# A change to a kernel

A Trainium2 kernel in raw Bass for eight cores. Each change is traced through the code before it is run; then its result is given, and at the end why.

## The inputs

From the reference program:

~~~python
kernel_name = 'mk_seq_preln_d1_jaxref_2048_41bc7e'
def setup_inputs(seed: int = 0):
    np.random.seed(seed)
    _w = jnp.asarray
    def _L0_attn_setup():
        import jax, jax.numpy as jnp
        import numpy as np
        B, S, DIM = (2, 2048, 2048)
        H, HD = (16, 128)
        WIN = 512
        ROPE_BASE = 10000.0
        INIT_STD = 0.02
        def _rope(x, cos, sin):
            x1 = x[..., 0::2]
            x2 = x[..., 1::2]
            c = cos[None, None]
            s = sin[None, None]
            r1 = x1 * c - x2 * s
            r2 = x1 * s + x2 * c
            return jnp.stack([r1, r2], axis=-1).reshape(x.shape)
        key = jax.random.key(seed)
        ks = jax.random.split(key, 5)
        x = jax.random.normal(ks[0], (B, S, DIM), dtype=jnp.float32)
        Wq = jax.random.normal(ks[1], (DIM, DIM), dtype=jnp.float32) * INIT_STD
        Wk = jax.random.normal(ks[2], (DIM, DIM), dtype=jnp.float32) * INIT_STD
        Wv = jax.random.normal(ks[3], (DIM, DIM), dtype=jnp.float32) * INIT_STD
        Wo = jax.random.normal(ks[4], (DIM, DIM), dtype=jnp.float32) * INIT_STD
        return {'x': x, 'Wq': Wq, 'Wk': Wk, 'Wv': Wv, 'Wo': Wo}
    _L0_attn_in = _L0_attn_setup()
    def _L0_ffn_setup():
        import jax, jax.numpy as jnp
        import numpy as np
        key = jax.random.key(seed)
        k1, k2, k3, k4, k5 = jax.random.split(key, 5)
        B, L, H, N = (2, 2048, 2048, 8192)
        x = jax.random.normal(k1, (B, L, H), dtype=jnp.float32)
        W0 = jax.random.normal(k2, (N, H), dtype=jnp.float32) * (1.0 / np.sqrt(H))
        bias0 = jax.random.normal(k3, (N,), dtype=jnp.float32) * 0.02
        W1 = jax.random.normal(k4, (H, N), dtype=jnp.float32) * (1.0 / np.sqrt(N))
        bias1 = jax.random.normal(k5, (H,), dtype=jnp.float32) * 0.02
        return {'x': x, 'W0': W0, 'bias0': bias0, 'W1': W1, 'bias1': bias1}
    _L0_ffn_in = _L0_ffn_setup()
    _d = {
        "L0_attn_x": _L0_attn_in["x"],
        "L0_attn_Wq": _L0_attn_in["Wq"],
        "L0_attn_Wk": _L0_attn_in["Wk"],
        "L0_attn_Wv": _L0_attn_in["Wv"],
        "L0_attn_Wo": _L0_attn_in["Wo"],
        "L0_ffn_W0": _L0_ffn_in["W0"],
        "L0_ffn_bias0": _L0_ffn_in["bias0"],
        "L0_ffn_W1": _L0_ffn_in["W1"],
        "L0_ffn_bias1": _L0_ffn_in["bias1"],
    }
    _x0 = _d["L0_attn_x"]
    _d["L0_attn_x"] = jax.random.normal(jax.random.fold_in(jax.random.key(seed), 1), (2, 8192, 2048), dtype=_x0.dtype)
    del _x0
    return _d
~~~

## The kernel

This version passes the check below. Parts that the changes do not touch are left out, as marked.

~~~python
import numpy as np
import ml_dtypes
from contextlib import ExitStack
import concourse.bass as bass
import concourse.mybir as mybir
from concourse.bass_utils import run_bass_kernel_spmd
F32 = mybir.dt.float32
F16 = mybir.dt.float16
BF16 = mybir.dt.bfloat16
AF = mybir.ActivationFunctionType
OP = mybir.AluOpType
AX = mybir.AxisListType
BF = ml_dtypes.bfloat16
B, S, D, H, HD, WIN = 2, 8192, 2048, 16, 128, 512
TOWN = 2048
CTX = TOWN + WIN
NI = D // 128
NT0 = CTX // 128
DFF = 8192
SCALE = float(HD) ** -0.5
NEGM = -1.0e9
EPS = 1e-5
DMA_SCRATCH = 16384
NPROJ = 224
NWO = 64
NQ = 4 * (NPROJ + NWO)
NSTEP = 256
NGRP = 64
NPAIR = 72
def item(i):
    u, r = divmod(i, 28)
    if r < 4:
        return u, 0, "kkvv"[r], r % 2
    b, r = divmod(r - 4, 6)
    return u, b + 1, "kkqqvv"[r], r % 2
def pair_of(i):
    u, r = divmod(i, 28)
    if r < 4:
        return 9 * u
    b, r = divmod(r - 4, 6)
    return 9 * u + 1 + 2 * b + r // 2
def step(s):
    u, r = divmod(s, 32)
    return u, 1 + r // 8, (r // 4) % 2, r % 4
def table(keys):
    t = {}
    for n, q in keys:
        t.setdefault(q, []).append(n)
    return t
S_KEY = [44 + (7 * s) // 2 + max(0, 16 - s // 4) for s in range(NSTEP)]
T_KEY = [k + 6 for k in S_KEY]
G_KEY = [T_KEY[4 * g + 3] + 2 for g in range(NGRP)]
V_KEY = [k + 4 for k in G_KEY]
PAIR_LAST = [i for i in range(NPROJ) if item(i)[2] != "v" and item(i)[3] == 1]
R_KEY = [4 * i + 10 for i in PAIR_LAST]
NTWO = 12
TR_KEY = ([-20, -15, -10, -5] + [4 * t for t in range(8)]
          + [32, 37, 42, 47, 52, 58, 64, 70])
TR_GAP = [0] * NTWO + [3] * (NT0 - NTWO)
def wq(t):
    return 4 * NPROJ + 16 * t
L2T_ITEM = [max(4 * t + 12, 20 + 2 * t) for t in range(8)]
L2T_KEY = [4 * (NPROJ + w) for w in L2T_ITEM]
T_S = table(enumerate(S_KEY))
T_T = table(enumerate(T_KEY))
T_G = table(enumerate(G_KEY))
T_V = table(enumerate(V_KEY))
T_M = table((s, k + 1) for s, k in enumerate(S_KEY))
T_X = table((s, k + 2) for s, k in enumerate(S_KEY))
T_N = table((s, k + 3) for s, k in enumerate(S_KEY))
T_C = table((s, k + 1) for s, k in enumerate(T_KEY))
T_O = table((g, k + 2) for g, k in enumerate(V_KEY))
T_OST = table((g, k + 3) for g, k in enumerate(V_KEY))
T_EV = table((i, 4 * i + 4) for i in range(NPROJ))
T_SW = table((r, 4 * i + 5) for r, i in enumerate(PAIR_LAST))
T_RM = table(enumerate(R_KEY))
T_RA = table((r, k + 1) for r, k in enumerate(R_KEY))
T_TR = [table((t, k + r * TR_GAP[t]) for t, k in enumerate(TR_KEY))
        for r in range(2)]
T_TE = [table((t, k + (2 if t < NTWO else 1 + 3 * r))
              for t, k in enumerate(TR_KEY)) for r in range(2)]
T_ST = table((t, k - 5) for t, k in enumerate(TR_KEY))
T_NM = table((t, k - 4) for t, k in enumerate(TR_KEY))
T_LN = table((t, k - 3) for t, k in enumerate(TR_KEY))
T_YA = table((w, 4 * (NPROJ + w) + 4) for w in range(NWO))
T_YS = table((w, 4 * (NPROJ + w) + 5) for w in range(NWO))
T_NM2 = table((t, wq(t) + 22) for t in range(16))
T_LN2 = table((t, wq(t) + 23) for t in range(16))
T_YST = table((t, wq(t) + 20) for t in range(16))
T_LST = table((t, wq(t) + 27) for t in range(16))
T_XL = table((t, max(wq(t) - 28, 0 if t == 0 else 4 * NPROJ + 1))
             for t in range(16))
T_LL = table((t, max(wq(t) + 28, L2T_KEY[t] - 12 if t < 2 else
                     L2T_KEY[t - 2] + 4)) for t in range(8))
T_L2T = table(enumerate(L2T_KEY))
T_L2E = table((t, k + 1) for t, k in enumerate(L2T_KEY))
T_TSUM = table([(0, L2T_KEY[7] + 4)])
Q0, Q1 = -26, NQ + 32
F2U = []
def visits(op, group, p0, p1):
    F2U.extend((op, t, p0, p1 - p0) for t in group)
GA, GB = (0, 1, 2, 3), (4, 5, 6, 7)
for _op, (_g, _h) in enumerate(((GA, GB), (GB, GA))):
    _o = 32 * _op
    for (_a, _b), _v in zip(((0, 6), (6, 12), (12, 20), (20, 26)), range(4)):
        visits(_op, _g, _o + _a, _o + _b)
        visits(_op, _h, _o + 8 * _v, _o + 8 * _v + 8)
    visits(_op, _g, _o + 26, _o + 32)
NU1, NU2 = 64, len(F2U)
NPOS = 64
F2_FIRST = [min(u for u, (o, t, p, n) in enumerate(F2U) if p <= q < p + n)
            for q in range(NPOS)]
F2_LAST = [max(u for u, (o, t, p, n) in enumerate(F2U) if p <= q < p + n)
           for q in range(NPOS)]
F2_T0 = {(o, t): min(u for u, x in enumerate(F2U) if x[:2] == (o, t))
         for o in range(2) for t in range(8)}
F2_T1 = {(o, t): max(u for u, x in enumerate(F2U) if x[:2] == (o, t))
         for o in range(2) for t in range(8)}
F2_ORD = {x: n for n, x in enumerate(sorted(F2_T1, key=lambda x: F2_T1[x]))}
NW1 = 12
W1_LOAD, W1S_MID = {}, {4: [8], 5: [9], 6: [10], 7: [11]}
_u = 0
for _q in range(NW1, NPOS):
    _u = max(min(_u + 1, F2_FIRST[_q] - 4), F2_LAST[_q - NW1])
    W1_LOAD.setdefault(_u, []).append(_q)
    W1S_MID.setdefault(min(_u + 2, F2_FIRST[_q] - 1), []).append(_q)
Y_ADD, Y_NEXT = {}, {}
for _op in range(2):
    for _t in range(8):
        _vis = [u for u, x in enumerate(F2U) if x[:2] == (_op, _t)]
        _v = _t % 3
        Y_ADD.setdefault(_vis[_v] + 1, []).append((_op, _t))
        Y_NEXT[_op, _t] = _vis[_v + 1]
def build_nc():
    nc = bass.Bass("TRN2", target_bir_lowering=False,
                   dynamic_dma_scratch_size=DMA_SCRATCH)
    def dram_in(name, shape, dtype=F32):
        return nc.dram_tensor(name, shape, dtype, kind="ExternalInput").ap()
    def dram_tmp(name, shape, dtype):
        return nc.dram_tensor(name, shape, dtype, kind="Internal").ap()
# ... lines 141 to 147 left out
    cc_in = dram_in("cc", [128, CTX], F16)
    ss_in = dram_in("ss", [128, CTX], F16)
    mrow_in = dram_in("mrow", [1, 128], BF16)
    one_in = dram_in("one", [1, 32], BF16)
# ... lines 152 to 159 left out
    out = nc.dram_tensor("out", [TOWN, D], F32, kind="ExternalOutput").ap()
    FB = (nc.sbuf_base + 31) // 32 * 32
    def at(name, shape, dt, off):
        return nc.alloc_sbuf_tensor_at(name, shape, dt, offset=FB + off)
# ... lines 164 to 166 left out
    xb = [at(f"xb{j}", [128, D], F32, 106496 + 8192 * j) for j in range(3)]
    kr = [at(f"kr{b}", [128, 1024], F16, 131072 + 2048 * b) for b in range(5)]
    vr = [at(f"vr{b}", [128, 1024], F16, 141312 + 2048 * b) for b in range(5)]
    qr = [at(f"qr{b}", [128, 1024], F16, 151552 + 2048 * b) for b in range(4)]
    ccs = at("ccs", [128, CTX], F16, 159744)
    sss = at("sss", [128, CTX], F16, 164864)
    pb = [at(f"pb{j}", [128, 512], F16, 169984 + 1024 * j) for j in range(4)]
    pt = [at(f"pt{j}", [128, 2048], F16, 174080 + 4096 * j) for j in range(2)]
    ptb = [at(f"ptb{j}", [128, 512], F16, 182272 + 1024 * j) for j in range(2)]
    ost = [at(f"ost{j}", [128, 512], F16, 184320 + 1024 * j) for j in range(4)]
    eb = [at(f"er{j}", [128, 1024], F16, 190464 + 2048 * j) for j in range(3)]
    es = [at(f"es{j}", [128, 1024], F16, 196608 + 2048 * j) for j in range(3)]
    lnb = [at(f"lnb{j}", [128, D], F16, 202752 + 4096 * j) for j in range(2)]
    wo = [at(f"wo{c}", [128, 8192], F16, 16384 * c) for c in range(4)]
    oT = [at("oT0", [128, 8192], F16, 81920), at("oT1", [128, 8192], F16, 114688)]
    yb = [at(f"yb{j}", [128, D], F32, o) for j, o in
          enumerate((98304, 106496, 65536, 73728))]
    xop = [at("xop0", [128, 7 * 4096], F16, 131072),
           at("xop1", [128, 7 * 4096], F16, 0)]
    w0r = [at(f"w0r{j}", [128, 16 * 512], F16, 81920 + 16384 * j)
           for j in range(3)]
    w0s = [at("w0s0", [128, 3 * 1024], F16, 196608),
           at("w0s1", [128, 3 * 1024], F16, 57344)]
    ts1 = at("ts1", [128, 512], F32, 63488)
    tac = at("tac", [128, 512], F32, 65536)
    tcc = at("tcc", [128, 512], F32, 67584)
    gst = [at("gst0", [128, 4 * 640], F16, 69632),
           at("gst1", [128, 4 * 640], F16, 202752)]
    l2b = [at(f"l2b{j}", [128, D], F16, 188416 + j * 4096) for j in range(2)]
    b1t = at("b1t", [128, 1024], F32, 73728)
    aq = [at(f"aq{j}", [128, 8 * 640], F16, o)
          for j, o in enumerate((120832, 77824, 88064))]
    asum = [[at(f"as{j}{i}", [128, 1024], F16, 188416 + 4096 * j + 2048 * i)
             for i in range(2)] for j in range(2)]
    w1s = [at(f"w1s{j}", [128, 7 * 512], F16, o) for j, o in enumerate(
        [131072 + 7168 * j for j in range(8)] + [98304, 105472, 196608, 203776])]
    ebuf = [at(f"eb{j}", [128, 2048], F32, 8192 * (j - 1) if j else 112640)
            for j in range(8)]
    qa = [at(f"qa{j}", [128, 512], F32, 57344 + 2048 * j) for j in range(8)]
    idh = at("idh_s", [128, 128], F16, 210944)
    mgt = at("mgt_s", [128, 128], F16, 211200)
    mle = at("mle_s", [128, 128], F16, 211456)
    pm = at("pm_s", [128, 128], mybir.dt.uint8, 211712)
    mrow = at("mrow_s", [1, 128], BF16, 211840)
    one = at("one_s", [1, 32], BF16, 212096)
    bias0_s = at("bias0_s", [128, 64], F32, 212160)
    stats = at("stats", [128, 48], F32, 212416)
    sm = at("sm", [128, 28], F32, 212608)
    aggr, rstd, nmr = sm[:, 0:4], sm[:, 4:6], sm[:, 6:8]
    rstdl, nmean, eps_t = sm[:, 8:10], sm[:, 10:12], sm[:, 12:13]
    sums, nmax, rec = sm[:, 16:20], sm[:, 20:24], sm[:, 24:28]
    ctx = ExitStack()
    with ctx:
        pk = ctx.enter_context(nc.psum_tensor("pk", [128, 3072], F32))
        ptr = [ctx.enter_context(nc.psum_tensor(f"ptr{j}", [128, 1024], F16))
               for j in range(2)]
        fs = {n: ctx.enter_context(nc.semaphore(n)) for n in (
            "sCst", "sRec", "sEps", "sTab", "sMsk", "sBn", "sAg", "sRs", "sNm", "sLn", "sTr",
            "sTe0", "sTe1", "sItem", "sEv", "sRm", "sRope", "sS", "sPc",
            "sMax", "sExp", "sNorm", "sT", "sPTc", "sG", "sPV", "sO", "sYe",
            "sL2T", "sXeD", "sXeA", "sXt", "sB0", "sW0S", "sF1P", "sF1E",
            "sF1A", "sGsum", "sGst0", "sGst1", "sAS", "sW1S", "sF2P",
            "sF2E", "sB1L", "sFin")}
        def sems(name, n):
            return [ctx.enter_context(nc.semaphore(f"{name}{j}"))
                    for j in range(n)]
        sX, sXp = sems("sX", 3), sems("sXp", 3)
        sWK, sWV, sWQ = sems("sWK", 2), sems("sWV", 2), sems("sWQ", 2)
        sSw, sOst, sOT, sWo = sems("sSw", 3), sems("sOst", 4), sems("sOT", 2), sems("sWo", 4)
        sXw, sYs, sLs, sLL = sems("sXw", 4), sems("sYs", 4), sems("sLs", 2), sems("sLL", 2)
        sW0L, sW1L, sA = sems("sW0L", 3), sems("sW1L", NW1), sems("sA", 3)
        sY, sOut = sems("sY", 8), sems("sOut", 8)
        def sc_bank(s):
            return pk[:, (s % 2) * 512:(s % 2) * 512 + 512]
        def dg_part(s):
            return pk[:, 1024 + (s % 4) * 128:1024 + (s % 4) * 128 + 128]
        def pj_bank(i):
            c = (3, 5)[i % 2] * 512
            return pk[:, c:c + 512]
        pv_bank = pk[:, 2048:2560]
        def tr_bank(t, r):
            return ptr[1 if r == 1 and t < NTWO else 0]
        def pe_transpose(tn, t, r):
            if r == 0:
                tn.wait_ge(fs["sLn"], t + 1)
                if t == 0:
                    tn.wait_ge(fs["sCst"], 16)
            if t < NTWO:
                if t >= 1:
                    tn.wait_ge(fs["sTe1" if r else "sTe0"], t)
            elif r == 1:
                tn.wait_ge(fs["sTe0"], t + 1)
            else:
                tn.wait_ge(fs["sTe0"], t)
                tn.wait_ge(fs["sTe1"], t)
            ins = None
            for j in range(8):
                ins = tn.transpose(
                    tr_bank(t, r)[:, j * 128:(j + 1) * 128],
                    lnb[t % 2][:, (8 * r + j) * 128:(8 * r + j + 1) * 128],
                    idh[:])
            ins.then_inc(fs["sTr"], 1)
        def pe_proj(tn, i, q):
            u, b, kind, half = item(i)
            w = wb[u % 2]["kvq".index(kind)]
            if q == 0:
                if i >= 2:
                    tn.wait_ge(fs["sEv"], i - 1)
                if half == 0 and b <= 1:
                    ws = {"k": sWK, "v": sWV, "q": sWQ}[kind]
                    if (b == 0) == (kind != "q"):
                        tn.wait_ge(ws[u % 2], 64 * (u // 2 + 1))
                if u == 0:
                    tn.wait_ge(fs["sTe0"], 4 * b + 4)
                    tn.wait_ge(fs["sTe1"], 4 * b + 4)
            bank = pj_bank(i)
            ins = None
            if kind == "v":
                tt, k0 = divmod(q, 2)
                tok = (2 * half + tt) * 128
                for k in range(8 * k0, 8 * k0 + 8):
                    ins = tn.matmul(
                        bank[:, tt * 256:(tt + 1) * 256],
                        ln1T[b][:, k * 512 + tok:k * 512 + tok + 128],
                        w[:, k * 256:(k + 1) * 256],
                        start=(k == 0), stop=(k == 15))
            else:
                for k in range(4 * q, 4 * q + 4):
                    c = k * 256 + half * 128
# ... lines 296 to 300 left out
        def pe_wo(tn, w, q):
            t, c = divmod(w, 4)
            b = t // 4
            if q == 0:
                if w < 2:
                    tn.wait_ge(fs["sEv"], NPROJ + w - 1)
                else:
                    tn.wait_ge(fs["sYe"], w - 1)
                if w < 4:
                    tn.wait_ge(sWo[c], 16)
                if w % 16 == 0:
                    tn.wait_ge(sOT[b % 2], 32 * (b // 2 + 1))
            bank = pj_bank(NPROJ + w)
            ins = None
# ... lines 315 to 321 left out
        def pe_scores(tn, s):
# ... lines 323 to 330 left out
            bank = sc_bank(s)
            q = qr[b - 1][:, h * 512 + qc * 128:h * 512 + (qc + 1) * 128]
            n1 = 512 - 128 * qc
            k0, k1 = h * 512 + qc * 128, h * 512
            if b == 1:
                tn.matmul(bank[:, 0:n1], mrow[:, :],
                          one[:, :].unsqueeze(1).broadcast_to([1, n1 // 32, 32]),
                          start=True, stop=False)
            tn.matmul(bank[:, 0:n1], q, kr[b - 1][:, k0:k0 + n1],
                      start=(b > 1), stop=True)
            if qc > 0:
                tn.matmul(bank[:, n1:512], q, kr[b][:, k1:k1 + 128 * qc],
                          start=True, stop=True)
            if s >= 1:
                tn.wait_ge(fs["sPc"], s)
            tn.matmul(dg_part(s), q, kr[b][:, k0:k0 + 128],
                      start=True, stop=True).then_inc(fs["sS"], 1)
        def pe_ptrans(tn, s):
            tn.wait_ge(fs["sNorm"], s + 1)
            if s >= 1:
                tn.wait_ge(fs["sPTc"], s)
            ins = None
            for j in range(4):
                c = (s % 2) * 512 + j * 128
                ins = tn.transpose(ptr[1][:, c:c + 128],
                                   pb[s % 4][:, j * 128:(j + 1) * 128], idh[:])
            ins.then_inc(fs["sT"], 1)
        def pe_pv(tn, g):
# ... lines 359 to 362 left out
            if h == 0:
                tn.wait_ge(fs["sEv"], 28 * u + 6 * b + 4)
            ins = None
            for qc in range(4):
# ... lines 367 to 379 left out
        def act_rstd(sc, n):
            j = n % 2
            sc.wait_ge(fs["sNm"], n + 1)
            sc.activation(rstdl[:, j:j + 1], aggr[:, 2 * j + 1:2 * j + 2],
                          AF.Ln, bias=eps_t).then_inc(fs["sRs"], 1)
            sc.wait_ge(fs["sRs"], 3 * n + 1)
            sc.activation(rstd[:, j:j + 1], rstdl[:, j:j + 1], AF.Exp,
                          scale=-0.5).then_inc(fs["sRs"], 1)
            sc.wait_ge(fs["sRs"], 3 * n + 2)
            sc.activation(nmr[:, j:j + 1], nmean[:, j:j + 1], AF.Identity,
                          scale=rstd[:, j:j + 1]).then_inc(fs["sRs"], 1)
            sc.wait_ge(fs["sRs"], 3 * n + 3)
        def act_norm(sc, t):
            act_rstd(sc, t)
            if t >= 2:
                sc.wait_ge(fs["sTr"], 2 * t - 2)
            sc.activation(lnb[t % 2][:], xb[t % 3][:], AF.Identity,
                          scale=rstd[:, t % 2:t % 2 + 1],
                          bias=nmr[:, t % 2:t % 2 + 1]).then_inc(fs["sLn"], 1)
        def ln1_dst(t, r):
            b, j = divmod(t, 4)
            return ln1T[b][:, :].rearrange("p (k c) -> p k c", k=16)[
                :, 8 * r:8 * r + 8, j * 128:(j + 1) * 128]
        def act_tevac(sc, t):
            sc.wait_ge(fs["sTr"], 2 * t + 2)
            sc.copy(ln1_dst(t, 1), tr_bank(t, 1)[:, :].rearrange(
                "p (k c) -> p k c", k=8)).then_inc(fs["sTe1"], 1)
        def act_item(sc, i):
            u, b, kind, half = item(i)
            sc.wait_ge(fs["sItem"], i + 1)
            if kind == "v":
                if u >= 1:
                    sc.wait_ge(fs["sPV"], 8 * (u - 1) + min(2 * b + 2, 8))
                dst = vr[b][:, half * 512:(half + 1) * 512]
                sc.copy(dst, pj_bank(i)).then_inc(fs["sEv"], 1)
            else:
                r = pair_of(i)
                if r >= 3:
                    sc.wait_ge(fs["sRope"], r - 2)
                dst = eb[r % 3][:, half * 512:(half + 1) * 512]
                sc.activation(dst, pj_bank(i), AF.Copy,
                              scale=SCALE if kind == "q" else 1.0
                              ).then_inc(fs["sEv"], 1)
        def act_exp(sc, s):
            sc.wait_ge(fs["sMax"], s + 1)
            if s >= 4:
                sc.wait_ge(fs["sT"], s - 3)
            j = s % 4
            sc.activation(pb[j][:], sc_bank(s), AF.Exp,
                          bias=nmax[:, j:j + 1], accum_out=sums[:, j:j + 1]
                          ).then_inc(fs["sExp"], 1)
        def act_ptcopy(sc, s):
            g, qc = divmod(s, 4)
            sc.wait_ge(fs["sT"], s + 1)
            if qc == 0 and g >= 2:
                sc.wait_ge(fs["sPV"], g - 1)
            sc.copy(pt[g % 2][:, qc * 512:(qc + 1) * 512],
                    ptr[1][:, (s % 2) * 512:(s % 2) * 512 + 512]
                    ).then_inc(fs["sPTc"], 1)
        def act_out(sc, g):
            sc.wait_ge(fs["sPV"], g + 1)
            if g >= 4:
                sc.wait_ge(sOst[g % 4], 16 * (g // 4))
            sc.copy(ost[g % 4][:], pv_bank).then_inc(fs["sO"], 1)
        def act_norm2(sc, t):
            act_rstd(sc, NT0 + t)
            if t >= 2:
                sc.wait_ge(sLs[t % 2], 16 * (t // 2))
            sc.activation(lnb[t % 2][:], yb[t % 4][:], AF.Identity,
                          scale=rstd[:, t % 2:t % 2 + 1],
                          bias=nmr[:, t % 2:t % 2 + 1]).then_inc(fs["sLn"], 1)
        def dve_stats(v, n, k, src):
            if k == 0 and n >= 2:
                v.wait_ge(fs["sLn"], n - 1)
            c = (n % 2) * 24 + k * 6
            v.bn_stats(stats[:, c:c + 6], src).then_inc(fs["sBn"], 1)
        def dve_chain(v, n):
            j = n % 2
            v.wait_ge(fs["sBn"], 4 * n + 4)
            v.bn_aggr(aggr[:, 2 * j:2 * j + 2], stats[:, 24 * j:24 * j + 24]
                      ).then_inc(fs["sAg"], 1)
            v.wait_ge(fs["sAg"], n + 1)
            v.tensor_scalar(nmean[:, j:j + 1], aggr[:, 2 * j:2 * j + 1],
                            -1.0, None, OP.mult).then_inc(fs["sNm"], 1)
        def dve_tevac(v, t):
            v.wait_ge(fs["sTr"], 2 * t + 1)
            v.tensor_copy(ln1_dst(t, 0), ptr[0][:, :].rearrange(
                "p (k c) -> p k c", k=8)).then_inc(fs["sTe0"], 1)
        def rope_cols(r):
            u, n = divmod(r, 9)
            b = (n + 1) // 2
            return u, b, n > 0 and n % 2 == 0
        def dve_rope_mul(v, r):
            u, b, isq = rope_cols(r)
            v.wait_ge(sSw[r % 3], 32 * (r // 3 + 1))
            if r == 0:
                v.wait_ge(fs["sTab"], 32)
            e = eb[r % 3][:, :].rearrange("p (h c) -> p h c", h=2)
            w = es[r % 3][:, :].rearrange("p (h c) -> p h c", h=2)
            cb = ccs[:, b * 512:(b + 1) * 512].unsqueeze(1).broadcast_to(
                [128, 2, 512])
            sb = sss[:, b * 512:(b + 1) * 512].unsqueeze(1).broadcast_to(
                [128, 2, 512])
            v.tensor_tensor(w, w, sb, OP.mult).then_inc(fs["sRm"], 1)
            v.tensor_tensor(e, e, cb, OP.mult).then_inc(fs["sRm"], 1)
        def dve_rope_add(v, r):
            u, b, isq = rope_cols(r)
            v.wait_ge(fs["sRm"], 2 * r + 2)
            if u >= 1:
                n = 8 * b if isq else min(8 * b + 8, 32)
                v.wait_ge(fs["sS"], 32 * (u - 1) + n)
            dst = qr[b - 1] if isq else kr[b]
            v.tensor_tensor(dst[:], eb[r % 3][:], es[r % 3][:], OP.add
                            ).then_inc(fs["sRope"], 1)
        def dve_merge(v, s):
            v.wait_ge(fs["sS"], s + 1)
            bank = sc_bank(s)
            v.copy_predicated(bank[:, 0:128], pm[:], dg_part(s)
                              ).then_inc(fs["sPc"], 1)
        def dve_max(v, s):
            v.wait_ge(fs["sPc"], s + 1)
            v.tensor_reduce(nmax[:, s % 4:s % 4 + 1], sc_bank(s), AX.X, OP.max,
                            negate=True).then_inc(fs["sMax"], 1)
        def dve_pnorm(v, s):
            j = s % 4
            v.wait_ge(fs["sExp"], s + 1)
            v.reciprocal(rec[:, j:j + 1], sums[:, j:j + 1]
                         ).then_inc(fs["sRec"], 1)
            v.wait_ge(fs["sRec"], s + 1)
            v.tensor_scalar(pb[j][:], pb[j][:], rec[:, j:j + 1], None,
                            OP.mult).then_inc(fs["sNorm"], 1)
        def dve_tri(v, g):
            v.wait_ge(fs["sPTc"], 4 * g + 4)
            src = pt[g % 2][:, :].rearrange("p (q c) -> p q c", q=4)[:, :, 0:128]
            dst = ptb[g % 2][:, :].rearrange("p (q c) -> p q c", q=4)
            le = mle[:, :].unsqueeze(1).broadcast_to([128, 4, 128])
            gt = mgt[:, :].unsqueeze(1).broadcast_to([128, 4, 128])
            v.tensor_tensor(dst, src, le, OP.mult).then_inc(fs["sG"], 1)
            v.wait_ge(fs["sG"], 2 * g + 1)
            v.tensor_tensor(src, src, gt, OP.mult).then_inc(fs["sG"], 1)
        def dve_yadd(v, w):
            t, c = divmod(w, 4)
            v.wait_ge(fs["sItem"], NPROJ + w + 1)
            if c == 0:
                v.wait_ge(sXw[t % 4], 16 * (t // 4 + 1))
            y = yb[t % 4][:, c * 512:(c + 1) * 512]
            v.tensor_tensor(y, y, pj_bank(NPROJ + w), OP.add
                            ).then_inc(fs["sYe"], 1)
        def dve_ystat(v, w):
            t, c = divmod(w, 4)
            v.wait_ge(fs["sYe"], w + 1)
            dve_stats(v, NT0 + t, c, yb[t % 4][:, c * 512:(c + 1) * 512])
        def sp_swap(s, r):
            s.wait_ge(fs["sEv"], PAIR_LAST[r] + 1)
            s.dma_start(es[r % 3][0:64, :], eb[r % 3][64:128, :]
                        ).then_inc(sSw[r % 3], 16)
            s.dma_start(es[r % 3][64:128, :], eb[r % 3][0:64, :]
                        ).then_inc(sSw[r % 3], 16)
        def sp_ostore(s, g):
            u, b, h, _ = step(4 * g)
            s.wait_ge(fs["sO"], g + 1)
            c = (2 * u + h) * 512
            s.dma_start(o_sp[(b - 1) * 128:b * 128, c:c + 512], ost[g % 4][:]
                        ).then_inc(sOst[g % 4], 16)
        def pool_oload(s, b, part):
            g = (48 if part == 0 else 56) + 2 * (b - 1)
            for gg in (g, g + 1):
                s.wait_ge(sOst[gg % 4], 16 * (gg // 4 + 1))
            if part == 0:
                s.wait_ge(fs["sItem"], (196, 224, 240, 256)[b - 1])
            c0, c1 = (0, 14 * 512) if part == 0 else (14 * 512, 8192)
            s.dma_start(oT[(b - 1) % 2][:, c0:c1],
                        o_sp[(b - 1) * 128:b * 128, c0:c1]
                        ).then_inc(sOT[(b - 1) % 2], 16)
        def sp_xload(s, t):
            if t < 4:
                s.wait_ge(fs["sItem"], 196 if t == 0 else 224)
            else:
                s.wait_ge(sYs[t % 4], 16 * (t // 4))
                s.wait_ge(fs["sLn"], NT0 + t - 3)
            s.dma_start(yb[t % 4][:],
                        x_ctx[WIN + t * 128:WIN + (t + 1) * 128, :]
                        ).then_inc(sXw[t % 4], 16)
        def sp_ystore(s, t):
            s.wait_ge(fs["sYe"], 4 * t + 4)
            s.dma_start(y_sp[t * 128:(t + 1) * 128, :], yb[t % 4][:]
                        ).then_inc(sYs[t % 4], 16)
        def sp_l2store(s, t):
            s.wait_ge(fs["sLn"], NT0 + t + 1)
            s.dma_start(l2_sp[t * 128:(t + 1) * 128, :], lnb[t % 2][:]
                        ).then_inc(sLs[t % 2], 16)
        def load_l2(s, t):
            s.wait_ge(sLs[t % 2], 16 * (t // 2 + 1))
            if t < 2:
                s.wait_ge(fs["sRope"], NPAIR)
            else:
                s.wait_ge(fs["sL2T"], 2 * (t - 1))
            s.dma_start(l2b[t % 2][:], l2_sp[t * 128:(t + 1) * 128, :]
                        ).then_inc(sLL[t % 2], 16)
        def bank(u, which):
            c = ((u % 2) * 3 + "XYZ".index(which)) * 512
            return pk[:, c:c + 512]
        def xblk(tp, blk):
            return xop[tp][:, blk * 4096:(blk + 1) * 4096]
        B11, B12, B21, B22, T1, T2, T4 = range(7)
        T3 = B12
        def w0raw(u, kh, nh):
            g = u // 2
            return w0r[g % 3][:, :].rearrange(
                "p (k n) -> p k n", n=512)[
                :, kh * 8:(kh + 1) * 8,
                (u % 2) * 256 + nh * 128:(u % 2) * 256 + (nh + 1) * 128]
        def w0sum(u, i):
            return w0s[u % 2][:, i * 1024:(i + 1) * 1024].rearrange(
                "p (k n) -> p k n", n=128)
        def gblk(u, blk):
            return gst[u % 2][:, :].rearrange(
                "p (i b c) -> p i b c", b=5, c=128)[:, :, blk, :]
# ... lines 598 to 600 left out
        def ablk(u, blk):
            nk = F2U[u][3]
            return aq[u % 3][:, 0:nk * 640].rearrange(
                "p (k b c) -> p k b c", b=5, c=128)[:, :, blk, :]
        def asblk(u, i):
            nk = F2U[u][3]
            return asum[u % 2][i][:, 0:nk * 128].rearrange(
                "p (k c) -> p k c", c=128)
        def alhs(u, blk, k):
            if blk >= S2:
                return asum[u % 2][blk - S2][:, k * 128:(k + 1) * 128]
            c = k * 640 + blk * 128
            return aq[u % 3][:, c:c + 128]
        def w1blk(pos, blk, n=1):
            return w1s[pos % NW1][:, blk * 512:(blk + n) * 512]
        def eacc(t8, i, n=1):
            return ebuf[t8][:, i * 512:(i + n) * 512]
# ... lines 618 to 621 left out
        def load_a(s, u):
            op, t8, p0, nk = F2U[u]
            st = p0 - 32 * op
            s.dma_start(aq[u % 3][:, 0:nk * 640].rearrange(
                "p (m c) -> p m c", c=640),
                gv[t8, :, st:st + nk, :]).then_inc(sA[u % 3], 16)
        def add_y(g, op, t8):
            g.dma_start(
                ebuf[t8][:, 0:2048].rearrange("p (h o) -> p h o", h=2),
                yv[t8 // 4, t8 % 4, :, :, op * 1024:(op + 1) * 1024],
                accum_op=OP.add).then_inc(sY[t8], 16)
        def load_b1(s, op):
            s.dma_start(b1t[:], bias1_r[0:1, op * 1024:(op + 1) * 1024
                                        ].partition_broadcast(128)
                        ).then_inc(fs["sB1L"], 16)
        def store_o(s, op, t8):
            s.wait_ge(fs["sFin"], 3 * (F2_ORD[op, t8] + 1))
            s.dma_start(
                ov[t8 // 4, t8 % 4, :, :, op * 1024:(op + 1) * 1024],
                ebuf[t8][:, 0:2048].rearrange("p (h o) -> p h o", h=2)
            ).then_inc(sOut[t8], 16)
        def load_w1(g, pos):
            g.dma_start(w1blk(pos, 0, 4), w1_l[pos * 128:(pos + 1) * 128, :]
                        ).then_inc(sW1L[pos % NW1], 16)
        def load_w0(g, gi, kq):
            n = gi % 16
            g.dma_start(w0r[gi % 3][:, kq * 4096:(kq + 1) * 4096],
                        w0_l[n * 128:(n + 1) * 128, kq * 4096:(kq + 1) * 4096]
                        ).then_inc(sW0L[gi % 3], 16)
# ... lines 651 to 663 left out
        def f1_prod(tn, u, which, first, lhs, rhs_blk, last):
            tp = u // 32
            ins = None
            for k in range(8):
                ins = tn.matmul(
                    bank(u, which), lhs[:, k, :],
                    xblk(tp, rhs_blk)[:, k * 512:(k + 1) * 512],
                    start=(first and k == 0), stop=(k == 7),
                    skip_group_check=not first)
            ins.then_inc(fs["sF1P"], 1)
# ... lines 674 to 700 left out
        def f2_prod(tn, u, which, first, lblk, bblk, last):
            op, t8, p0, nk = F2U[u]
            ins = None
            for k in range(nk):
                ins = tn.matmul(
                    bank(u, which), alhs(u, lblk, k),
                    w1blk(p0 + k, bblk),
                    start=(first and k == 0), stop=(k == nk - 1),
                    skip_group_check=not first)
            ins.then_inc(fs["sF2P"], 1)
# ... lines 711 to 734 left out
        def f1_gelu(sc, u, blk_, src, n):
            sc.activation(gblk(u, blk_),
                          src.rearrange("p (i c) -> p i c", c=128),
                          AF.Gelu, bias=bias0_s[:, n:n + 1]
                          ).then_inc(fs["sF1A"], 1)
        def x_evac_a(sc, t):
            sc.wait_ge(fs["sL2T"], 2 * t + 2)
            sc.copy(x_dst(t, 1), ptr[1][:, :].rearrange(
                "p (k c) -> p k c", k=8)).then_inc(fs["sXeA"], 1)
        def x_dst(t, r):
            tp, tt = divmod(t, 8)
            b = (B11, B12, B21, B22)[2 * r + tt // 4]
            c = (tt % 4) * 128
            return xblk(tp, b).rearrange(
                "p (k s) -> p k s", k=8)[:, :, c:c + 128]
# ... lines 750 to 768 left out
        def f1_gsum(v, u):
            v.wait_ge(fs["sF1A"], 5 * u + 5)
            v.tensor_add(gblk(u, S1), gblk(u, A21), gblk(u, A22)
                         ).then_inc(fs["sGsum"], 1)
            v.tensor_sub(gblk(u, S3), gblk(u, A11), gblk(u, A21)
                         ).then_inc(fs["sGsum"], 1)
        def f2_asum(v, u):
            v.wait_ge(sA[u % 3], 16 * (u // 3 + 1))
            v.tensor_sub(asblk(u, 0), ablk(u, S1), ablk(u, A11)
                         ).then_inc(fs["sAS"], 1)
            v.wait_ge(fs["sAS"], 2 * u + 1)
            v.tensor_sub(asblk(u, 1), ablk(u, A12), asblk(u, 0)
                         ).then_inc(fs["sAS"], 1)
        def x_evac_v(v, t):
            v.wait_ge(fs["sL2T"], 2 * t + 1)
            v.tensor_copy(x_dst(t, 0), ptr[0][:, :].rearrange(
                "p (k c) -> p k c", k=8)).then_inc(fs["sXeD"], 1)
# ... lines 786 to 815 left out
                         ).then_inc(fs["sW1S"], 1)
        def f2_evac(v, u):
            op, t8, p0, nk = F2U[u]
            first, last = u == F2_T0[op, t8], u == F2_T1[op, t8]
            n = 7 * u
            q = qa[t8][:]
            v.wait_ge(fs["sF2P"], n + 1)
            if first:
                if u == 0:
                    v.wait_ge(fs["sF1A"], 5 * NU1)
                if op == 0:
                    v.wait_ge(fs["sGst0"], 16 * 32)
                else:
                    v.wait_ge(fs["sFin"], 3 * (F2_ORD[0, t8] + 1))
                    v.wait_ge(sOut[t8], 16)
                v.tensor_copy(q, bank(u, "X")).then_inc(fs["sF2E"], 1)
                v.wait_ge(fs["sB1L"], 16 * (op + 1))
            else:
                if u == Y_NEXT[op, t8]:
                    v.wait_ge(sY[t8], 16 * (op + 1))
                v.tensor_add(q, q, bank(u, "X")).then_inc(fs["sF2E"], 1)
            for i, (pe, acc, bk) in enumerate((
                    (2, C21, "Y"), (3, C22, "Z"), (4, C11, "X"),
                    (5, C22, "Y"), (6, C21, "Z"), (7, C12, "Y"))):
                v.wait_ge(fs["sF2P"], n + pe)
                if i in (3, 4):
                    v.wait_ge(fs["sF2E"], n + i)
                c = eacc(t8, acc)
                if first and i in (0, 1, 2, 5):
                    h = 512 * (acc % 2)
                    v.tensor_add(c, b1t[:, h:h + 512], bank(u, bk)
                                 ).then_inc(fs["sF2E"], 1)
                else:
                    v.tensor_add(c, c, bank(u, bk)).then_inc(fs["sF2E"], 1)
                if i == 2:
                    for pos in W1S_MID.get(u, ()):
                        f2_wsum(v, pos)
                if i == 4 and u + 1 < NU2:
                    f2_asum(v, u + 1)
            if last:
                v.wait_ge(fs["sF2E"], n + 7)
                for acc in (C12, C21, C22):
                    c = eacc(t8, acc)
                    v.tensor_add(c, c, q).then_inc(fs["sFin"], 1)
        with nc.Block() as blk:
            @blk.sync
            def _(s):
                s.dma_start(idh[:], idh_in).then_inc(fs["sCst"], 16)
                for t in range(3):
                    s.dma_start(xb[t][:], x_ctx[t * 128:(t + 1) * 128, :]
                                ).then_inc(sX[t], 16)
                s.dma_start(ccs[:], cc_in).then_inc(fs["sTab"], 16)
                s.dma_start(sss[:], ss_in).then_inc(fs["sTab"], 16)
                s.dma_start(pm[:], pm_in).then_inc(fs["sMsk"], 16)
                s.dma_start(mgt[:], mgt_in).then_inc(fs["sMsk"], 16)
                s.dma_start(mle[:], mle_in).then_inc(fs["sMsk"], 16)
                s.dma_start(mrow[:], mrow_in).then_inc(fs["sMsk"], 16)
                s.dma_start(one[:], one_in).then_inc(fs["sMsk"], 16)
                s.dma_start(bias0_s[:], bias0_t).then_inc(fs["sB0"], 16)
                for q in range(Q0, Q1):
                    for r in T_SW.get(q, ()):
                        sp_swap(s, r)
                    for g in T_OST.get(q, ()):
                        sp_ostore(s, g)
                    for t in T_XL.get(q, ()):
                        sp_xload(s, t)
                    for t in T_YST.get(q, ()):
                        sp_ystore(s, t)
                    for t in T_LST.get(q, ()):
                        sp_l2store(s, t)
                    for t in T_LL.get(q, ()):
                        load_l2(s, t)
                for t in range(8, 10):
                    load_l2(s, t)
                for u in range(NU1):
                    tp, m = divmod(u, 32)
                    if 10 + u < 16:
                        load_l2(s, 10 + u)
                    s.wait_ge(fs["sGsum"], 2 * (u + 1))
                    s.dma_start(
                        gv[4 * tp:4 * tp + 4, :, m, :].rearrange("i p c -> p i c"),
                        gst[u % 2][:, :].rearrange("p (i c) -> p i c", i=4)
                    ).then_inc(fs["sGst0" if u % 2 == 0 else "sGst1"], 16)
                    if u == 61:
                        s.wait_ge(fs["sGst0"], 16 * 28)
                        s.wait_ge(fs["sGst1"], 16 * 28)
                        s.wait_ge(fs["sF1P"], 7 * 60)
                        s.wait_ge(fs["sW0S"], 4 * 60)
                        load_a(s, 0)
                    if u == 62:
                        s.wait_ge(fs["sF1P"], 7 * 62)
                        s.wait_ge(fs["sW0S"], 4 * 62)
                        load_a(s, 1)
                        load_a(s, 2)
                        s.wait_ge(fs["sGst0"], 16 * 32)
                        load_b1(s, 0)
                s.wait_ge(fs["sGst0"], 16 * 32)
                s.wait_ge(fs["sGst1"], 16 * 32)
                for u in range(NU2 - 3):
                    s.wait_ge(fs["sF2P"], 7 * (u + 1))
                    load_a(s, u + 3)
                    if u == 10:
                        s.wait_ge(fs["sF2E"], 7 * 8)
                        load_b1(s, 1)
                for t8 in range(8):
                    s.wait_ge(sOut[t8], 32)
            @blk.gpsimd
            def _(g):
                def load_w(u, k, sm):
                    for kg in range(4):
                        n = ((u * 3 + "kvq".index(k)) * 4 + kg) * 128
                        g.dma_start(
                            wb[u % 2]["kvq".index(k)][
                                :, kg * 1024:(kg + 1) * 1024],
                            wqkv[n:n + 128, :]).then_inc(sm[u % 2], 16)
                def load_x(t):
                    g.wait_ge(fs["sLn"], t - 2)
                    g.dma_start(xb[t % 3][:], x_ctx[t * 128:(t + 1) * 128, :]
                                ).then_inc(sXp[t % 3], 16)
                load_w(0, "k", sWK)
                load_w(0, "v", sWV)
                for t in range(3, NT0):
# ... lines 938 to 948 left out
                for c in range(4):
                    g.wait_ge(fs["sItem"], 200 + 6 * c)
                    g.dma_start(wo[c][:], wo_l[c * 128:(c + 1) * 128, :]
                                ).then_inc(sWo[c], 16)
                    if c == 2:
                        pool_oload(g, 1, 1)
# ... lines 955 to 1070 left out
            def _(v):
                v.memset(eps_t, EPS).then_inc(fs["sEps"], 1)
                for q in range(Q0, Q1):
# ... lines 1074 to 1091 left out
                    for r in T_RA.get(q, ()):
                        dve_rope_add(v, r)
                    for g in T_G.get(q, ()):
                        dve_tri(v, g)
# ... lines 1096 to 1105 left out
                    if q in T_TSUM:
                        for j in range(4):
                            v.wait_ge(sOst[j], 16 * 16)
                        for part in range(4):
                            x_tsum(v, 0, part)
# ... lines 1111 to 1143 left out
                        f2_asum(v, 0)
                    v.wait_ge(fs["sF1P"], 7 * u + 7)
                    v.tensor_add(ts1[:], ts1[:], bank(u, "Y")
                                 ).then_inc(fs["sF1E"], 1)
                f1_gsum(v, NU1 - 1)
                for u in range(NU2):
                    f2_evac(v, u)
    return nc
def _host_prep(inputs):
    x = np.asarray(inputs["L0_attn_x"], dtype=np.float32)
    wq = np.asarray(inputs["L0_attn_Wq"], dtype=np.float32)
    wk = np.asarray(inputs["L0_attn_Wk"], dtype=np.float32)
    wv = np.asarray(inputs["L0_attn_Wv"], dtype=np.float32)
    wo = np.asarray(inputs["L0_attn_Wo"], dtype=np.float32)
    w0 = np.asarray(inputs["L0_ffn_W0"], dtype=np.float32)
    b0 = np.asarray(inputs["L0_ffn_bias0"], dtype=np.float32)
    w1 = np.asarray(inputs["L0_ffn_W1"], dtype=np.float32)
    b1 = np.asarray(inputs["L0_ffn_bias1"], dtype=np.float32)
    perm = np.concatenate([
        h * HD + np.concatenate([np.arange(0, HD, 2), np.arange(1, HD, 2)])
        for h in range(H)])
    def unit_cols(wt):
        return wt.reshape(4, 4, 128, 8, 256).transpose(3, 0, 2, 1, 4).reshape(
            8, 4, 128, 1024)
    wqkv = np.ascontiguousarray(np.stack(
        [unit_cols(wk.T[:, perm]), unit_cols(wv.T), unit_cols(wq.T[:, perm])],
        axis=1)).reshape(8 * 3 * 4 * 128, 1024)
    wo_l = np.ascontiguousarray(
        wo.T.reshape(16, 128, 4, 512).transpose(2, 1, 0, 3)).reshape(512, 8192)
    w0_l = np.ascontiguousarray(
        w0.T.reshape(16, 128, 16, 512).transpose(2, 1, 0, 3)
    ).reshape(16 * 128, 8192)
    w1_l = np.ascontiguousarray(
        w1.T.reshape(32, 2, 128, 2, 1024).transpose(3, 0, 2, 1, 4)
    ).reshape(64 * 128, 2048)
    bias0_t = np.ascontiguousarray(b0.reshape(64, 128).T)
    bias1_r = np.ascontiguousarray(b1.reshape(1, D))
    idh = np.eye(128, dtype=np.float16)
    rr, cc_ = np.arange(128)[:, None], np.arange(128)[None, :]
    mgt = (rr > cc_).astype(np.float16)
    mle = (rr <= cc_).astype(np.float16)
    pm = (cc_ <= rr).astype(np.uint8)
    one = np.ones((1, 32), dtype=BF)
    def per_core_inputs(core):
        q = core % 4
        b = core // 4
        r0 = q * TOWN - WIN
        if q == 0:
            xc = np.concatenate(
                [np.zeros((WIN, D), np.float32), x[b, 0:TOWN]], axis=0)
        else:
            xc = x[b, r0: r0 + TOWN + WIN]
        xc = np.ascontiguousarray(xc)
        pos = np.maximum(np.arange(r0, r0 + CTX), 0).astype(np.float32)
        inv = (1.0 / (10000.0 ** (np.arange(0, HD, 2, dtype=np.float32) / HD))
               ).astype(np.float32)
        fr = pos[None, :] * inv[:, None]
        c64 = np.cos(fr).astype(np.float32)
        s64 = np.sin(fr).astype(np.float32)
        cc = np.concatenate([c64, c64], axis=0).astype(np.float16)
        ss = np.concatenate([-s64, s64], axis=0).astype(np.float16)
        mrow = np.full((1, 128), NEGM if q == 0 else 0.0, np.float32).astype(BF)
        return dict(x_ctx=xc, wqkv=wqkv, wo_l=wo_l, w0_l=w0_l, w1_l=w1_l,
                    bias0_t=bias0_t, bias1_r=bias1_r,
                    cc=np.ascontiguousarray(cc), ss=np.ascontiguousarray(ss),
                    mrow=mrow, one=one, idh=idh, mgt=mgt, mle=mle, pm=pm)
    return [per_core_inputs(c) for c in range(8)]
def kernel(**inputs):
    in_maps = _host_prep(inputs)
    nc = build_nc()
    res = run_bass_kernel_spmd(nc, in_maps, core_ids=list(range(8)))
    x = np.asarray(inputs["L0_attn_x"])
    full = np.empty((B, S, D), dtype=np.float32)
    for c in range(8):
        b, q = c // 4, c % 4
        full[b, q * TOWN:(q + 1) * TOWN, :] = res.results[c]["out"]
    return full
~~~

## The check

Each version is built for the chip and then run in the instruction-level simulator with its race detector on. The run must end, and the outputs must be finite and agree with the reference within bounds. A version can fail by a data race, a semaphore race, a deadlock, NaN or inf, wrong values, a read of memory that it has not written, or a refusal by the build. The simulator fills memory that was never written with NaN and refuses most reads of bytes that still belong to an earlier tile.

## Change 1, to the kernel above

~~~diff
--- before.py
+++ after.py
@@ -52,7 +52,7 @@
 G_KEY = [T_KEY[4 * g + 3] + 2 for g in range(NGRP)]
 V_KEY = [k + 4 for k in G_KEY]
 PAIR_LAST = [i for i in range(NPROJ) if item(i)[2] != "v" and item(i)[3] == 1]
-R_KEY = [4 * i + 10 for i in PAIR_LAST]
+R_KEY = [4 * i + 7 for i in PAIR_LAST]
 NTWO = 12
 TR_KEY = ([-20, -15, -10, -5] + [4 * t for t in range(8)]
           + [32, 37, 42, 47, 52, 58, 64, 70])
@@ -72,7 +72,6 @@
 T_O = table((g, k + 2) for g, k in enumerate(V_KEY))
 T_OST = table((g, k + 3) for g, k in enumerate(V_KEY))
 T_EV = table((i, 4 * i + 4) for i in range(NPROJ))
-T_SW = table((r, 4 * i + 5) for r, i in enumerate(PAIR_LAST))
 T_RM = table(enumerate(R_KEY))
 T_RA = table((r, k + 1) for r, k in enumerate(R_KEY))
 T_TR = [table((t, k + r * TR_GAP[t]) for t, k in enumerate(TR_KEY))
@@ -232,7 +231,7 @@
                     for j in range(n)]
         sX, sXp = sems("sX", 3), sems("sXp", 3)
         sWK, sWV, sWQ = sems("sWK", 2), sems("sWV", 2), sems("sWQ", 2)
-        sSw, sOst, sOT, sWo = sems("sSw", 3), sems("sOst", 4), sems("sOT", 2), sems("sWo", 4)
+        sOst, sOT, sWo = sems("sOst", 4), sems("sOT", 2), sems("sWo", 4)
         sXw, sYs, sLs, sLL = sems("sXw", 4), sems("sYs", 4), sems("sLs", 2), sems("sLL", 2)
         sW0L, sW1L, sA = sems("sW0L", 3), sems("sW1L", NW1), sems("sA", 3)
         sY, sOut = sems("sY", 8), sems("sOut", 8)
@@ -471,7 +470,7 @@
             return u, b, n > 0 and n % 2 == 0
         def dve_rope_mul(v, r):
             u, b, isq = rope_cols(r)
-            v.wait_ge(sSw[r % 3], 32 * (r // 3 + 1))
+            v.wait_ge(fs["sEv"], PAIR_LAST[r] + 1)
             if r == 0:
                 v.wait_ge(fs["sTab"], 32)
             e = eb[r % 3][:, :].rearrange("p (h c) -> p h c", h=2)
@@ -480,11 +479,14 @@
                 [128, 2, 512])
             sb = sss[:, b * 512:(b + 1) * 512].unsqueeze(1).broadcast_to(
                 [128, 2, 512])
-            v.tensor_tensor(w, w, sb, OP.mult).then_inc(fs["sRm"], 1)
+            v.tensor_tensor(w[0:64], e[64:128], sb[64:128], OP.mult
+                            ).then_inc(fs["sRm"], 1)
+            v.tensor_tensor(w[64:128], e[0:64], sb[0:64], OP.mult
+                            ).then_inc(fs["sRm"], 1)
             v.tensor_tensor(e, e, cb, OP.mult).then_inc(fs["sRm"], 1)
         def dve_rope_add(v, r):
             u, b, isq = rope_cols(r)
-            v.wait_ge(fs["sRm"], 2 * r + 2)
+            v.wait_ge(fs["sRm"], 3 * r + 3)
             if u >= 1:
                 n = 8 * b if isq else min(8 * b + 8, 32)
                 v.wait_ge(fs["sS"], 32 * (u - 1) + n)
@@ -529,12 +531,6 @@
             t, c = divmod(w, 4)
             v.wait_ge(fs["sYe"], w + 1)
             dve_stats(v, NT0 + t, c, yb[t % 4][:, c * 512:(c + 1) * 512])
-        def sp_swap(s, r):
-            s.wait_ge(fs["sEv"], PAIR_LAST[r] + 1)
-            s.dma_start(es[r % 3][0:64, :], eb[r % 3][64:128, :]
-                        ).then_inc(sSw[r % 3], 16)
-            s.dma_start(es[r % 3][64:128, :], eb[r % 3][0:64, :]
-                        ).then_inc(sSw[r % 3], 16)
         def sp_ostore(s, g):
             u, b, h, _ = step(4 * g)
             s.wait_ge(fs["sO"], g + 1)
@@ -873,8 +869,6 @@
                 s.dma_start(one[:], one_in).then_inc(fs["sMsk"], 16)
                 s.dma_start(bias0_s[:], bias0_t).then_inc(fs["sB0"], 16)
                 for q in range(Q0, Q1):
-                    for r in T_SW.get(q, ()):
-                        sp_swap(s, r)
                     for g in T_OST.get(q, ()):
                         sp_ostore(s, g)
                     for t in T_XL.get(q, ()):
@@ -1201,7 +1195,7 @@
         c64 = np.cos(fr).astype(np.float32)
         s64 = np.sin(fr).astype(np.float32)
         cc = np.concatenate([c64, c64], axis=0).astype(np.float16)
-        ss = np.concatenate([-s64, s64], axis=0).astype(np.float16)
+        ss = np.concatenate([s64, -s64], axis=0).astype(np.float16)
         mrow = np.full((1, 128), NEGM if q == 0 else 0.0, np.float32).astype(BF)
         return dict(x_ctx=xc, wqkv=wqkv, wo_l=wo_l, w0_l=w0_l, w1_l=w1_l,
                     bias0_t=bias0_t, bias1_r=bias1_r,
~~~

### Trace

1. The diff, hunk by hunk.
 - `R_KEY` moves from `4*i + 10` to `4*i + 7`; `T_RM` and `T_RA` (key + 1) move with it.
 - `T_SW` is removed.
 - The three semaphores `sSw` are removed.
 - `dve_rope_mul` now waits on `sEv`. It reads `eb[r%3]` halves crosswise, reads `sss`, writes `es[r%3]` in two instructions, then multiplies `e` in place. `sRm` rises by 3 per pair.
 - `dve_rope_add` waits for `3*r + 3`.
 - `sp_swap` and its call in the SP loop are removed.
 - The host table `ss` swaps the signs of its halves.

2. Values. Before, the DMA put `eb[64:128]` into `es[0:64]`, and `ss[0:64]` was `-s`, so the low half of `es` became -s·x2. The high half was s·x1. Now `w[0:64] = e[64:128] * sb[64:128]`, and the new `ss` holds `-s64` in rows 64:128, giving -s·x2. `w[64:128] = e[0:64] * sb[0:64]` uses `s64`, giving s·x1. Angle rows repeat, so row p and row p+64 share a frequency. The products match the old ones, f16 rounding included. No other printed line reads `sss`, so the sign move has no second consumer there.

3. Operand legality. Each new instruction covers 64 partitions, 2 heads, 512 columns. `e`, `w` and `sb` are 3-D views with partition as dim 0, and the slices step that dim by one row. Inputs of the first start at partition 64, both of them; its output starts at 0. Inputs of the second start at 0, its output at 64. The Trainium skill, on VectorE, puts the danger in two SBUF inputs that start in different quadrants; here each instruction's two inputs share one. An output in another quadrant only makes instructions be held. All operands are f16 in SBUF, starting on even addresses, so nothing here calls for a refusal.

4. Producer wait. Does `sEv >= PAIR_LAST[r] + 1` cover both halves of `eb`? `act_item` increments `sEv` once per item on ScalarE, a strict FIFO queue. r=0: `PAIR_LAST[0]` is 1, wait 2, so items 0 and 1 are done. r=1: block 1's k items are 4 and 5, wait 6. r=71: the last q item of u=7, b=4 is 196+4+18+3 = 221, wait 222. Every half is evacuated and its increment fires at completion. The old DMA used the same threshold.

5. Reuse of `es`. Pair r writes `es[r%3]`, last read by `dve_rope_add(r-3)`. For r=3, `act_item` waits `sRope >= r - 2` = 1 before it writes `eb[0]`, and its `sEv` then reaches the Vector wait. So add 0 has completed before the new `es[0]` writes. At r=71 the wait is 69, so adds 0 through 68 are done. The same chain orders `eb` reuse. Both halves of `es` are written before the add, so none is unwritten.

6. Count of `sRm`. Three increments per pair: after pair 0 it is 3, after pair 1 it is 6, after pair 71 it is 216. The add waits for 3, 6 and 216. All increments come from VectorE in order, and the add therefore sees completed writes of both `es` halves and of `e`. This closes the read-after-write that the skill's VectorE page says the pipeline drain does not make safe.

7. In-place multiply. Can `e = e * cb` overwrite `e` while the two new instructions still read it? No semaphore stands between them, whereas `dve_tri` does put `v.wait_ge(fs["sG"], 2 * g + 1)` between a read of `src` and its in-place rewrite. The order here is read first, write later, on one in-order queue. Hold rule: instruction 2 has its first input at quadrant 0 after 2, so it is held until instruction 1 finishes. Instruction 3 writes from quadrant 0 after an output in quadrant 2, so it is held until instruction 2 finishes. Thus the chip finishes both reads before `e` changes. By the skill's model the machine orders this pair, and the stale case it measures is a read after a write, the other direction. What remains is whether the race detector asks for an explicit semaphore on this direction. The printed lines do not decide that.

8. Earlier keys: can moving the multiply to 4i+7 and the add to 4i+8 deadlock? The multiply needs ScalarE's item at key 4i+4, earlier. The add for u ≥ 1 needs `sS`. u=1, b=0: i=29, key 124; sS 8 means step 7, key 44+24+15 = 83. u=1, b=4 k: i=51, key 212; step 31 has key 44+108+9 = 161. u=7, b=0: i=197, key 796; step 199 has key 740. u=7, b=4 k: i=219, key 884; step 223 has key 824. Each needed score comes at least 40 keys earlier. Consumers of `sRope` only get it sooner.

9. Overwriting `kr` or `qr` earlier. `kr[b]` is read by block b and by block b+1, whose last step count is 8b+8, capped at 32: exactly the wait. `qr[b-1]` is read by block b only, count 8b. Those waits are unchanged, so the earlier key cannot run ahead of readers.

10. Waits that leave with `sp_swap`. SP loses `sEv` waits. Do later SP DMAs lean on them? `sp_xload` for t < 4 has its own `sItem` wait of 196 or 224. `load_l2`, whose `l2b` at 188416 to 196608 overlaps `eb`, waits `sRope >= NPAIR` for t < 2, and every rope add comes after every multiply that reads `eb`. `sp_ostore` waits `sO`. `es` at 196608 is aliased by `w0s0`; its writer `f1_wsum` is left out, and nothing printed there changed.

11. Weighing. Values, counts, reuse and schedule close. The riskiest new access is the in-place `v.tensor_tensor(e, e, cb, OP.mult)` directly behind two reads of `e`; queue order and the quadrant hold close it on the machine. The extra wait in `dve_tri` leaves a real chance that the detector reports a data race there, which would come on the first pair. The forecast is a pass, with a data race as the alternative.

Verdict before the run: it passes the check (chance of passing: 66 in 100).

### Result

The version failed with a data race.

~~~text
RaceCondition: Single-core race (core 0)
WRITE(er0_85) without proper synchronization with prior op READ(er0_85) which is DVE instruction #61, but this WRITE is only synchronized with DVE instructions through #54.
Prior Instruction I-24227 : DVE TensorTensor out=[dt.float16@es0_88_set:[[1024, 64], [1, 1024]]] in=[dt.float16@er0_85_set+65536:[[1024, 64], [1, 1024]], dt.float16@sss_72_set+163840:[[2560, 64], [0, 2], [1, 512]]] op=AluOpType.mult  update:S[sRm]++1
Current Instruction I-24229 : DVE TensorTensor out=[dt.float16@er0_85_set:[[1024, 128], [1, 1024]]] in=[dt.float16@er0_85_set:[[1024, 128], [1, 1024]], dt.float16@ccs_71_set:[[2560, 128], [0, 2], [1, 512]]] op=AluOpType.mult  update:S[sRm]++1
~~~

## Trying a fix

Step 7 left this open: `er0_85` is `eb[0]`. Prior I-24227, DVE instruction #61, reads its upper half; current I-24229 rewrites all of it, synchronized only through #54. The in-place multiply needs both crosswise reads counted first: `sRm >= 3 * r + 2`.

~~~diff
--- before.py
+++ after.py
@@ -484,4 +484,5 @@
             v.tensor_tensor(w[64:128], e[0:64], sb[0:64], OP.mult
                             ).then_inc(fs["sRm"], 1)
+            v.wait_ge(fs["sRm"], 3 * r + 2)
             v.tensor_tensor(e, e, cb, OP.mult).then_inc(fs["sRm"], 1)
         def dve_rope_add(v, r):
~~~

Each earlier pair adds 3 to `sRm`, so `3 * r + 2` counts both products of pair r before `e` is rewritten: 2 for pair 0, 215 for pair 71. Both increments precede the wait on VectorE, so it cannot deadlock. The add still waits for `3 * r + 3`. The remaining risk is an ordering in left-out lines that leaned on `sp_swap` or `sSw`; the printed waits stand without them, so a pass is likely. Chance of passing: 90 in 100.

The patched version passed the check.

The run confirms that `v.wait_ge(fs["sRm"], 3 * r + 2)` satisfies the detector and that no second fault shows in this check; the patched version was not run on a chip. The patch cures the fault and keeps the whole change. It gives up only queueing the in-place multiply before both crosswise products have completed. The printed lines show no other place with the slip.

## Why change 1 failed

A write can need a wait or an explicit drain that covers an earlier read of the same bytes, even on one engine's queue, as here the write of all of `e` behind the reads of its halves. The rule comes from the race detector's message.

In the passing kernel the multiply before it touched `w` and `sb` only. The reader of `eb` was the swap DMA, and `v.wait_ge(sSw[r % 3], 32 * (r // 3 + 1))` covered it.

On a chip (not run), the Trainium skill's VectorE model holds the third instruction: its output starts in quadrant 0 after one starting in quadrant 2, so it starts only when earlier Vector instructions have finished. By that model only the checker objects.

The trace in hindsight. Step 7 found the pair, then settled it with the queue and the quadrant hold, and left the detector's demand as "The printed lines do not decide that." Step 11 gave the doubt too little weight. The check fails on the detector's report, so the chip model could not close it. `dve_tri` was the evidence: `v.wait_ge(fs["sG"], 2 * g + 1)` stands between a VectorE read of `src` and its in-place rewrite, where no data written by the first instruction is read by the second. That wait serves only a write after a read on one engine, and step 7 quoted it.

The counts of step 4 for `sEv` and of step 6 for `sRm` recount correctly, and the patched version keeps them. Step 8's "at least 40 keys earlier" is true of the four cases it lists but not of every pair: for u=1, b=3 the k pair ends at i=45, its add has key 188, and the score it needs, step 31, has key 161, only 27 keys earlier. The score still comes first, so no deadlock follows. Step 10's "every rope add comes after every multiply that reads `eb`" is true only of the last add; the wait `sRope >= NPAIR` includes that add, so its conclusion stands.

To carry over. In raw Bass, when a change puts a new read of a buffer before an in-place write on the same engine, look for a semaphore wait between them; the detector asked for one here, even where VectorE's hold would order the pair.
